# First-layer residual add moved from the vector engine to GpSimd, interleaved with the edge-row gathers

A Trainium2 kernel in raw Bass, reviewed for correctness before it was run.

## The reference

~~~python
import numpy as np
import jax
import jax.numpy as jnp
def _softmax(x, axis=-1):
    return jax.nn.softmax(x, axis=axis)
def _gelu(x):
    return jax.nn.gelu(x, approximate=True)
def _silu(x):
    return jax.nn.silu(x)
def _sigmoid(x):
    return jax.nn.sigmoid(x)
def _layernorm(x, axis=-1, eps=1e-05):
    m = jnp.mean(x, axis=axis, keepdims=True)
    v = jnp.var(x, axis=axis, keepdims=True)
    return (x - m) / jnp.sqrt(v + eps)
def _scatter_add(tgt, idx, src, axis=0):
    return tgt.at[idx].add(src)
def _segment_sum(src, seg, n):
    return jax.ops.segment_sum(src, seg, n)
kernel_name = 'mk_gnn_preln_d2_gnn_r64_73597c'
def setup_inputs(seed: int=0):
    np.random.seed(seed)
    _w = jnp.asarray
    def _rec_inputs():
        import jax
        import jax.numpy as jnp
        _gk = jax.random.key(seed)
        x = -0.000202 + 1 * jax.random.normal(jax.random.fold_in(_gk, 1), (100000, 128), jnp.float32)
        src = jax.random.randint(jax.random.fold_in(_gk, 2), (50000,), 0, 100000, jnp.int32)
        dst = jax.random.randint(jax.random.fold_in(_gk, 3), (50000,), 0, 100000, jnp.int32)
        _o = jnp.argsort(dst, stable=True)
        src = src[_o]
        dst = dst[_o]
        edge_type_200 = jax.random.randint(jax.random.fold_in(_gk, 13), (50000,), 0, 200, jnp.int32)
        return (x, src, dst, edge_type_200)
    x, src, dst, edge_type_200 = _rec_inputs()
    def _L0_gnn_setup():
        import jax, jax.numpy as jnp
        import numpy as np
        N = 50000
        E = 500000
        R = 200
        DIN = 128
        DREL = 128
        DOUT = 128
        SLOPE = 0.01
        key = jax.random.key(seed)
        ks = jax.random.split(key, 6)
        x = jax.random.normal(ks[0], (N, DIN), dtype=jnp.float32)
        relation_embedding = jax.random.normal(ks[1], (R, DREL), dtype=jnp.float32)
        edge_index = jax.random.randint(ks[2], (2, E), 0, N, dtype=jnp.int32)
        edge_type = jax.random.randint(ks[3], (E,), 0, R, dtype=jnp.int32)
        W1 = jax.random.normal(ks[4], (2 * DIN + DREL, DOUT), dtype=jnp.float32) * 0.05
        b1 = jnp.zeros((DOUT,), dtype=jnp.float32)
        w2 = jax.random.normal(ks[5], (DOUT,), dtype=jnp.float32) * 0.05
        return {'x': x, 'relation_embedding': relation_embedding, 'W1': W1, 'b1': b1, 'w2': w2, 'edge_index': edge_index, 'edge_type': edge_type}
    _L0_gnn_all = _L0_gnn_setup()
    _L0_gnn_in = {k: v for k, v in _L0_gnn_all.items() if k in ('relation_embedding', 'W1', 'b1', 'w2')}
    del _L0_gnn_all
    def _L1_gnn_setup():
        import jax, jax.numpy as jnp
        import numpy as np
        N_NODES = 100000
        N_EDGES = 25000
        D_FEAT = 128
        key = jax.random.key(seed)
        k1, k2, k3 = jax.random.split(key, 3)
        feats = jax.random.normal(k1, (N_NODES, D_FEAT), dtype=jnp.float32)
        src = jax.random.randint(k2, (N_EDGES,), 0, N_NODES, dtype=jnp.int64)
        dst = jax.random.randint(k3, (N_EDGES,), 0, N_NODES, dtype=jnp.int64)
        return {'feats': feats, 'src': src, 'dst': dst}
    _L1_gnn_all = _L1_gnn_setup()
    _L1_gnn_in = {k: v for k, v in _L1_gnn_all.items() if k in ()}
    del _L1_gnn_all
    return {'x': x, 'src': src, 'dst': dst, 'edge_type_200': edge_type_200, 'L0_gnn_relation_embedding': _L0_gnn_in['relation_embedding'], 'L0_gnn_W1': _L0_gnn_in['W1'], 'L0_gnn_b1': _L0_gnn_in['b1'], 'L0_gnn_w2': _L0_gnn_in['w2']}
def reference(x, src, dst, edge_type_200, L0_gnn_relation_embedding, L0_gnn_W1, L0_gnn_b1, L0_gnn_w2):
    import jax
    import jax.numpy as jnp
    def _L0_gnn_ref(x, relation_embedding, W1, b1, w2, edge_index, edge_type):
        import jax, jax.numpy as jnp
        import numpy as np
        N = 50000
        E = 500000
        R = 200
        DIN = 128
        DREL = 128
        DOUT = 128
        SLOPE = 0.01
        src, dst = (edge_index[0], edge_index[1])
        n = x.shape[0]
        triple = jnp.concatenate([x[src], x[dst], relation_embedding[edge_type]], axis=1)
        c = triple @ W1 + b1
        b = jax.nn.leaky_relu(c @ w2, SLOPE)
        seg_max = jax.ops.segment_max(b, dst, num_segments=n)
        ex = jnp.exp(b - seg_max[dst])
        denom = jax.ops.segment_sum(ex, dst, num_segments=n)
        alpha = ex / denom[dst]
        out = jax.ops.segment_sum(c * alpha[:, None], dst, num_segments=n)
        return jax.nn.leaky_relu(out, SLOPE)
    def _L1_gnn_ref(feats, src, dst):
        import jax, jax.numpy as jnp
        import numpy as np
        N_NODES = 100000
        N_EDGES = 25000
        D_FEAT = 128
        n_nodes = feats.shape[0]
        msgs = feats[src]
        agg = jax.ops.segment_sum(msgs, dst, num_segments=n_nodes)
        deg = jax.ops.segment_sum(jnp.ones_like(dst, dtype=feats.dtype), dst, num_segments=n_nodes)
        out = jnp.where((deg > 0)[:, None], agg, feats)
        return out
    edge_index = jnp.stack([src, dst])
    h = jnp.maximum(_layernorm(x, axis=-1), 0.0)
    x = x + _L0_gnn_ref(h, L0_gnn_relation_embedding, L0_gnn_W1, L0_gnn_b1, L0_gnn_w2, edge_index, edge_type_200)
    h = jnp.maximum(_layernorm(x, axis=-1), 0.0)
    x = x + _L1_gnn_ref(h, src, dst)
    return x
_drawn_inputs = setup_inputs
def setup_inputs(seed=0):
    import zlib
    import numpy as np
    out = dict(_drawn_inputs(seed))
    spreads = {'L0_gnn_b1': (0.0, 0.1)}
    factors = {'L0_gnn_w2': 6.054}
    for name, (base, spread) in spreads.items():
        noise = np.random.default_rng([zlib.crc32(name.encode()), seed]).standard_normal(out[name].shape)
        drawn = base * np.exp(spread * noise) if base else spread * noise
        out[name] = jnp.asarray(drawn.astype(out[name].dtype))
    for name, factor in factors.items():
        out[name] = (out[name] * factor).astype(out[name].dtype)
    return out
~~~

## The kernel before

This version passed the check below.

Parts that the change does not touch are left out, as marked.

~~~python
import concourse.bass as bass
from concourse import mybir
from contextlib import ExitStack
P = 128
D = 128
GS = 16
BG = 4
NBLK = GS // BG
EPS = 1e-5
SLOPE = 0.01
FAR = float(2.0 ** 100)
SKIP = float(2 ** 20)
OFF = 200.0
def wait(engine, semaphore, value):
    if isinstance(value, int) and value <= 0:
        return
    engine.wait_ge(semaphore, value)
class Steps:
    def __init__(self, engine, semaphore, done):
        self.engine, self.semaphore, self.done = engine, semaphore, done
        self.n = 0
    def mark(self, instruction):
# ... lines 23 to 29 left out
def general_path(nc, ctx, sem, buffers, x, src_e, dst_e, typ_e, out):
    f32, i32, u32 = mybir.dt.float32, mybir.dt.int32, mybir.dt.uint32
    ALU, ACT, AX = mybir.AluOpType, mybir.ActivationFunctionType, mybir.AxisListType.X
    ident, w1a, w1s, ub, relw, R, te_p, c_p, y_p, xe, ae, sel, rows, tiny = buffers
    N, T = x.shape[0], dst_e.shape[1] // P
    NP = -(-N // (GS * P)) * GS * P
    C = D + 1
    full, rest = N // P, N % P
    def table(name, n, m):
        return nc.dram_tensor(name, (n, m), f32, kind="Internal").ap()
# ... lines 40 to 90 left out
    NORM = 9
    def tile_of(e, t):
        return e[:, bass.ds(t * P, P)].rearrange("o (p c) -> (o p) c", p=P)
    def rows_of(a, t, n=P):
        return a[bass.ds(t * P, n), :]
    def gather(into, a, at, n, moved):
        nc.gpsimd.indirect_dma_start(out=into, out_offset=None, in_=a,
                                     in_offset=bass.IndirectOffsetOnAxis(ap=at.bitcast(u32), axis=0),
                                     bounds_check=n, oob_is_err=False).then_inc(moved, 16)
    def scatter(a, at, from_, n, moved):
        nc.gpsimd.indirect_dma_start(out=a, out_offset=bass.IndirectOffsetOnAxis(ap=at.bitcast(u32), axis=0), in_=from_,
                                     in_offset=None, bounds_check=n, oob_is_err=False).then_inc(moved, 16)
    with nc.Block() as block:
# ... lines 104 to 128 left out
    with nc.Block() as block:
        walk, inner, moved = sem("g_messages"), sem("g_messages_dve"), sem("g_messages_moved")
        K, KD = 151, 2 * NORM + 8
        roots = Roots("g_messages", 2)
        @block.sync
        def _(sp):
# ... lines 135 to 141 left out
            sp.wait_ge(walk, K * T + 1)
        @block.gpsimd
        def _(pool):
            last_row, last_rel = nc.gpsimd.to_reg(N - 1), nc.gpsimd.to_reg(R - 1)
            with nc.gpsimd.Fori(0, T) as t:
                pool.wait_ge(walk, K * t + 49)
                pool.sem_inc(turned, 1)
                gather(x_src, x, src_i, last_row, moved)
                gather(x_dst, x, dst_i, last_row, moved)
                gather(gathered, relw_d, typ_i, last_rel, moved)
                gather(best0, max_d, dst_i, last_row, moved)
                pool.wait_ge(moved, 80 * t + 64)
                pool.sem_inc(walk, 64)
# ... lines 155 to 199 left out
    with nc.Block() as block:
        walk, inner, moved = sem("g_sums"), sem("g_sums_dve"), sem("g_sums_moved")
        KS, KSD = 86, 5
        @block.sync
        def _(sp):
# ... lines 205 to 209 left out
            sp.wait_ge(walk, KS * T + 1)
        @block.gpsimd
        def _(pool):
            last_row = nc.gpsimd.to_reg(N - 1)
            with nc.gpsimd.Fori(0, T) as t:
                pool.wait_ge(walk, KS * t + 33)
                pool.sem_inc(turned, 1)
                gather(best0, max_d, dst_i, last_row, moved)
                gather(gathered, sum_d, dst_i, last_row, moved)
                pool.wait_ge(moved, 48 * t + 32)
                pool.sem_inc(walk, 32)
# ... lines 221 to 299 left out
    with nc.Block() as block:
        walk, inner, moved = sem("g_agg"), sem("g_agg_dve"), sem("g_agg_moved")
        KG, KGD = 85, NORM + 3
        roots = Roots("g_agg", 1)
        @block.sync
        def _(sp):
# ... lines 306 to 310 left out
            sp.wait_ge(walk, KG * T + 1)
        @block.gpsimd
        def _(pool):
            last_row = nc.gpsimd.to_reg(N - 1)
            with nc.gpsimd.Fori(0, T) as t:
                pool.wait_ge(walk, KG * t + 33)
                pool.sem_inc(turned, 1)
                gather(x_src, mid_d, src_i, last_row, moved)
                gather(gathered, agg_d, dst_i, last_row, moved)
                pool.wait_ge(moved, 48 * t + 32)
                pool.sem_inc(walk, 32)
# ... lines 322 to 353 left out
    def second_layer(chain, roots, t):
        norm_relu(chain, h_src, x_src, roots, t, 0)
        chain.then(v.tensor_scalar(other, gathered[:, D:C], 0.5, None, ALU.is_lt))
        chain.then(v.scalar_tensor_tensor(h_dst, h_src, other, gathered[:, 0:D], ALU.mult, ALU.add))
        chain.then(v.tensor_tensor(x_dst, x_src, h_dst, ALU.add))
    dense("g_second", mid_d, agg_d, out, NORM + 3, Roots("g_second", 1), second_layer)
UN = 3
UE = 2
NODES = UN * P
SLOTS = UE * P
QU = 4
XS = 13
XE = 16
CR = 32
TB = 3
LB = 8
SB_ = 16
AHEAD = 12
LAG = 23
MID = 192.0
FOREIGN = 400.0
# ... lines 375 to 382 left out
def gnn_two_layers(nc, x, src_e, dst_e, typ_e, rel, w1, b1, w2, out):
    f32, bf16, i32, u32 = mybir.dt.float32, mybir.dt.bfloat16, mybir.dt.int32, mybir.dt.uint32
    ALU, ACT, AX = mybir.AluOpType, mybir.ActivationFunctionType, mybir.AxisListType.X
    N = x.shape[0]
    W = dst_e.shape[1]
    EC = W // P
    CH = EC // 4
    R = rel.shape[0]
    RB = R - P
    C = D + 1
    NU = -(-N // NODES)
    NQ = -(-NU // QU)
    TC = 3
    TU = -(-NU // TC)
    assert TU * TC == NU and TU <= P and UN * NU + 1 <= 1024 and EC % 4 == 0
    REST = N - (NU - 1) * NODES
    assert NU - (NQ - 1) * QU == 1 and P < REST < 2 * P
    starts_d = nc.dram_tensor("starts_d", (1024, 1), i32, kind="Internal").ap()
    scan_d = nc.dram_tensor("scan_d", (NU, 4 * SLOTS), f32, kind="Internal").ap()
    place_d = nc.dram_tensor("place_d", (NU, SLOTS), bf16, kind="Internal").ap()
    types_d = nc.dram_tensor("types_d", (NU, SLOTS), bf16, kind="Internal").ap()
    x1_d = nc.dram_tensor("x1_d", (N, D), f32, kind="Internal").ap()
    ctx = ExitStack()
    with ctx:
        def sb(name, shape, dt):
            return ctx.enter_context(nc.sbuf_tensor(name, shape, dt))
        def pb(name, shape, dt):
            return ctx.enter_context(nc.psum_tensor(name, shape, dt))
        def sem(name):
            return ctx.enter_context(nc.semaphore(name))
        ident = sb("ident", [P, P], f32)
        row = sb("row", [P, NODES], f32)
        col = sb("col", [P, 2], f32)
        colp = sb("colp", [P, UN], f32)
        gbase = sb("gbase", [P, TC], f32)
        fold = sb("fold", [P, 32], f32)
# ... lines 419 to 433 left out
        general = sb("general", [P, 1], i32)
        idx_t = sb("idx_t", [P, UE * NU], u32)
        plc_t = sb("plc_t", [P, UE * NU], f32)
        none_t = sb("none_t", [P, UN * NU], f32)
        xn = sb("xn", [P, XS, QU * UN, D], f32)
        xe = sb("xe", [P, XE, UE, D], f32)
        an = sb("an", [P, 3, UN, D], f32)
        ae = sb("ae", [P, 2, UE, D], f32)
        th = sb("th", [P, 2, 2 * SLOTS], f32)
# ... lines 443 to 447 left out
        sel = sb("sel", [P, 2, NODES + 2 * P], f32)
        lr = sb("lr", [P, 2, UN, D + 2], f32)
        scn = sb("scn", [SB_, 2, 4, SLOTS], f32)
        soft = sb("soft", [SB_, 6, SLOTS], f32)
# ... lines 452 to 454 left out
        LC = LB * (UN + UE)
# ... lines 456 to 482 left out
        def part(n, start=None):
            if start is not None:
                taken[0] = start
            at = taken[0]
            taken[0] += n
            assert taken[0] <= XS * QU * UN * D
            return scratch[:, at:at + n]
        with ExitStack() as ctx1:
# ... lines 491 to 513 left out
            NIN = 7
            block = ctx1.enter_context(nc.Block())
            @block.sync
            def _(sp):
# ... lines 518 to 528 left out
                sp.wait_ge(k_startl, 16)
                sp.dma_start(fs[:, :, 0:3], starts_d[0:UN * NU, :].rearrange("(k p j) o -> p k (j o)", p=TU, j=UN),
                             allow_slow_non_contiguous=True).then_inc(k_startl, 16)
                sp.dma_start(fs[:, :, 3:4], starts_d[UN:UN + UN * NU, :].rearrange("(k p j) o -> p k (j o)", p=TU, j=UN)[:, :, 0:1],
                             allow_slow_non_contiguous=True).then_inc(k_startl, 16)
                sp.wait_ge(k_rows, 1)
# ... lines 535 to 538 left out
                sp.wait_ge(k_out, 48)
            @block.gpsimd
            def _(pool):
                g = nc.gpsimd
                steps = Steps(pool, k_pool, 0)
                g.iota(row[:, :], pattern=[[1, NODES]], base=0, channel_multiplier=0, allow_small_or_imprecise_dtypes=True)
                g.iota(row32[:, :], pattern=[[1, 32]], base=0, channel_multiplier=0, allow_small_or_imprecise_dtypes=True)
                g.iota(col[:, :], pattern=[[P, 2]], base=0, channel_multiplier=1, allow_small_or_imprecise_dtypes=True)
                g.iota(colp[:, :], pattern=[[P, UN]], base=-int(MID), channel_multiplier=1, allow_small_or_imprecise_dtypes=True)
                g.iota(gbase[:, :], pattern=[[TU, TC]], base=0, channel_multiplier=1, allow_small_or_imprecise_dtypes=True)
                g.memset(ident[:, :], 0.0)
# ... lines 550 to 610 left out
            def _(dve):
# ... lines 612 to 675 left out
                steps.then(v.tensor_scalar(fo0, pf, float(NODES), None, ALU.is_ge))
                steps.then(v.scalar_tensor_tensor(fo, pf, 0.0, fo0, ALU.is_lt, ALU.add))
                steps.then(v.scalar_tensor_tensor(far, fo, SKIP, pf, ALU.mult, ALU.add))
                steps.then(v.tensor_scalar(pq, far, FOREIGN, None, ALU.min))
# ... lines 680 to 700 left out
        with nc.If(flag == 0), ExitStack() as ctx2:
            class Layer:
                def __init__(self, n):
# ... lines 704 to 715 left out
                    self.y = sem(f"y_{n}")
                    self.own = sem(f"own_{n}")
                    self.x1 = sem(f"x1_{n}")
            L1, L2 = Layer(1), Layer(2)
            x_in = Ring(sem, "x_in", XS, 32)
            stored = Ring(sem, "stored", XS, 32)
            gathered = Ring(sem, "gathered", XE // QU, 16 * UE * QU)
            tables_in = Ring(sem, "tables_in", TB, 32)
            scn_in = Ring(sem, "scn_in", 2, 16)
            s_turn, s_ev, s_selT, s_oh, s_c, s_cs, s_lr = (sem(name) for name in ("turn", "ev", "selT", "oh", "c", "cs", "lr"))
            s_b, s_bT, s_d, s_w, s_sB, s_wT, s_al, s_soft = (sem(name) for name in ("b", "bT", "d", "w", "sB", "wT", "al", "soft"))
            LNB = [(lo, min(lo + LB, NU)) for lo in range(0, NU, LB)]
            SMB = [(lo, min(lo + SB_, NU)) for lo in range(0, NU, SB_)]
            LN_OF = {u: j for j, (lo, hi) in enumerate(LNB) for u in range(lo, hi)}
            SM_OF = {u: k for k, (lo, hi) in enumerate(SMB) for u in range(lo, hi)}
            LN_END = {hi - 1: j for j, (lo, hi) in enumerate(LNB)}
            SM_END = {hi - 1: k for k, (lo, hi) in enumerate(SMB)}
            def column(u, e):
                return (UE * (u // TU) + e) * TU + u % TU
            def xs_of(L, u):
                slot = (L.first_sb + u // QU) % XS
                return xn[:, slot, u % QU * UN:(u % QU + 1) * UN, :]
            def xe_of(L, u):
                return xe[:, (L.first_unit + u) % XE, :, :]
            def valid(u):
                return 0 <= u < NU
            def parts_of(a, q):
                at = q * QU * NODES
                if q < NQ - 1:
                    half = QU * UN // 2
                    return [(a[at + h * half * P:at + (h + 1) * half * P, :].rearrange("(g p) d -> p g d", p=P),
                             h * half, (h + 1) * half, P) for h in range(2)]
                return [(a[at:at + P, :].rearrange("(g p) d -> p g d", p=P), 0, 1, P),
                        (a[at + P:N, :].rearrange("(g p) d -> p g d", p=REST - P), 1, 2, REST - P)]
            block = ctx2.enter_context(nc.Block())
            @block.sync
            def _(sp):
                def load_x(L, a, q):
                    n = L.first_sb + q
                    if n >= XS:
                        sp.wait_ge(stored.of(n - XS), stored.count(n - XS))
                    if L is L2:
                        sp.wait_ge(stored.of(q), stored.count(q))
                    for rows_, g0, g1, np_ in parts_of(a, q):
                        sp.dma_start(xn[0:np_, n % XS, g0:g1, :], rows_).then_inc(x_in.of(n), 16)
                def load_tables(q):
                    wait(sp, s_selT, QU * (q - TB + 1))
                    wait(sp, s_oh, QU * (q - TB + 1))
                    lo, hi = QU * q, min(QU * (q + 1), NU)
                    sp.sem_inc(L1.row_turns, 1)
                    for to, table in ((plr, place_d), (tyr, types_d)):
                        sp.dma_start(to[:, q % TB, 0:(hi - lo) * SLOTS],
                                     table[lo:hi, :].rearrange("g s -> (g s)").partition_broadcast(P)
                                     ).then_inc(tables_in.of(q), 16)
                def load_scan(k):
                    lo, hi = SMB[k]
                    wait(sp, s_al, k - 1)
                    sp.dma_start(scn[0:hi - lo, k % 2, :, :].rearrange("g a b -> g (a b)"), scan_d[lo:hi, :]).then_inc(scn_in.of(k), 16)
                def store(L, a, q):
                    n = L.first_sb + q
                    sp.wait_ge(L.x1, min(QU * (q + 1), NU))
                    for rows_, g0, g1, np_ in parts_of(a, q):
                        sp.dma_start(rows_, xn[0:np_, n % XS, g0:g1, :]).then_inc(stored.of(n), 16)
                for q in range(5):
                    load_x(L1, x, q)
                for q in range(2):
                    load_tables(q)
                load_scan(0)
                load_scan(1)
                behind = 7
                for t in range(NQ + behind):
                    if t + 2 < NQ:
                        load_tables(t + 2)
                    if t + 5 < NQ:
                        load_x(L1, x, t + 5)
                    if t % 4 == 2 and 2 <= t // 4 + 1 < len(SMB):
                        load_scan(t // 4 + 1)
                    if t >= behind:
                        store(L1, x1_d, t - behind)
                for q in range(5):
                    load_x(L2, x1_d, q)
                behind = 1
                for t in range(NQ + behind):
                    if t + 5 < NQ:
                        load_x(L2, x1_d, t + 5)
                    if t >= behind:
                        store(L2, out, t - behind)
                for n in range(2 * NQ - XS, 2 * NQ):
                    sp.wait_ge(stored.of(n), stored.count(n))
            @block.gpsimd
            def _(pool):
                last_row = nc.gpsimd.to_reg(N - 1)
                def gather(L, a, u):
                    if L.first_unit + u >= XE:
                        before = u - XE
                        if before >= 0:
                            pool.wait_ge(L.nrm, before + 1)
                    pool.sem_inc(L.turns, 1)
                    for e in range(UE):
                        j = column(u, e)
                        nc.gpsimd.indirect_dma_start(out=xe_of(L, u)[:, e, :], out_offset=None, in_=a,
                                                     in_offset=bass.IndirectOffsetOnAxis(ap=idx_t[:, j:j + 1], axis=0),
                                                     bounds_check=last_row, oob_is_err=False
                                                     ).then_inc(gathered.of((L.first_unit + u) // QU), 16)
                for u in range(NU):
                    gather(L1, x, u)
                for n in range(NQ - XS, NQ):
                    pool.wait_ge(stored.of(n), stored.count(n))
                pool.wait_ge(L1.nrm, NU)
                for u in range(NU):
                    gather(L2, x1_d, u)
            OWN, EDGE = slice(0, LB * UN), slice(LB * UN, LC)
            def gather_count(L, q):
                n = L.first_sb + q
                units = sum(min(QU, NU - m % NQ * QU) for m in range(n % (XE // QU), n + 1, XE // QU))
                return 16 * UE * units
            @block.vector
            def _(dve):
                v = nc.vector
                def stats(L, u):
                    if not valid(u):
                        return
                    j = LN_OF[u]
                    n = L.first_sb + u // QU
                    if u % QU == 0:
                        dve.wait_ge(x_in.of(n), x_in.count(n))
                        dve.wait_ge(gathered.of(n), gather_count(L, u // QU))
                    at = u - LNB[j][0]
                    for i in range(UN):
                        v.bn_stats(st[:, j % 2, UN * at + i, :], xs_of(L, u)[:, i, :])
                    for e in range(UE):
                        last = v.bn_stats(st[:, j % 2, LB * UN + UE * at + e, :], xe_of(L, u)[:, e, :])
                    if u in LN_END:
                        ln.mark(last)
                def ln_piece(L, s, piece):
                    j = LN_END.get(s + AHEAD - 1) if piece < 3 else LN_END.get(s + AHEAD - 2)
                    if j is None:
                        return
                    msum, dm, m2, dm2, m2e, t0, t1 = (tiny[:, c, :] for c in range(7))
                    s_ = st[:, j % 2, :, :]
                    r = rstd[:, j % 2, :]
                    lo, hi = LNB[j]
                    if piece == 0:
                        ln.settle()
                        v.tensor_tensor(msum, s_[:, :, 1], s_[:, :, 4], ALU.add)
                        v.tensor_tensor(dm, s_[:, :, 1], s_[:, :, 4], ALU.subtract)
                        ln.mark(v.tensor_tensor(m2, s_[:, :, 2], s_[:, :, 5], ALU.add))
                    if piece == 1:
                        ln.settle()
                        v.scalar_tensor_tensor(dm2, dm, 0.25, dm, ALU.mult, ALU.mult)
                        ln.mark(v.tensor_scalar(m2e, m2, 1.0 / D, EPS, ALU.mult, ALU.add))
                    if piece == 2:
                        ln.settle()
                        v.tensor_tensor(var[:, :], dm2, m2e, ALU.add).then_inc(L.var, 1)
                    if piece == 3:
                        dve.wait_ge(L.rstd0, j + 1)
                        ln.mark(v.tensor_tensor(t0, var[:, :], rstd0[:, :], ALU.mult))
                    if piece == 4:
                        ln.settle()
                        ln.mark(v.scalar_tensor_tensor(t1, t0, -0.5, rstd0[:, :], ALU.mult, ALU.mult))
                    if piece == 5:
                        ln.settle()
                        if j >= 2:
                            dve.wait_ge(L.nrm, LNB[j - 2][1])
                        ln.mark(v.scalar_tensor_tensor(r, t1, 1.5, rstd0[:, :], ALU.add, ALU.mult))
                        if L is L2:
                            ln.settle()
                            k = UN * (hi - lo)
                            ln.mark(v.tensor_tensor(r[:, 0:k], r[:, 0:k], none_t[:, UN * lo:UN * hi], ALU.mult))
                    if piece == 6:
                        ln.settle()
                        v.scalar_tensor_tensor(nbias[:, j % 2, :], msum, -0.5, r, ALU.mult, ALU.mult).then_inc(L.rstd, 1)
                mF, mB, d, w, sF, sB = (soft[:, c, :] for c in range(6))
                def softmax_piece(s, piece):
                    after = {0: 1, 1: 2, 2: 3, 3: 4, 4: 5, 5: 6, 6: 7}[piece]
                    k = SM_END.get(s - after)
                    if k is None:
                        return
                    lo, hi = SMB[k]
                    n = hi - lo
                    reset = scn[0:n, k % 2, :, :]
                    if piece == 0:
                        dve.wait_ge(s_cs, hi)
                        wait(dve, s_bT, k)
                        b = cs[:, lo % CR:lo % CR + n, :, D].rearrange("p u e -> p e u")
                        v.scalar_tensor_tensor(sc[:, :, 0:n], b, SLOPE, b, ALU.mult, ALU.max).then_inc(s_b, 1)
                    if piece == 1:
                        dve.wait_ge(scn_in.of(k), scn_in.count(k))
                        dve.wait_ge(s_bT, k + 1)
                        sm.mark(v.tensor_tensor_scan(mF[0:n, :], reset[:, 0, :], s_p[0:n, 0:SLOTS], -FAR, ALU.add, ALU.max))
                    if piece == 2:
                        sm.settle()
                        sm.mark(v.tensor_tensor_scan(mB[0:n, ::-1], reset[:, 1, ::-1], mF[0:n, ::-1], -FAR, ALU.add, ALU.max))
                    if piece == 3:
                        sm.settle()
                        wait(dve, s_w, k)
                        v.tensor_tensor(d[0:n, :], s_p[0:n, 0:SLOTS], mB[0:n, :], ALU.subtract).then_inc(s_d, 1)
                    if piece == 4:
                        dve.wait_ge(s_w, k + 1)
                        sm.mark(v.tensor_tensor_scan(sF[0:n, :], reset[:, 2, :], w[0:n, :], 0.0, ALU.mult, ALU.add))
                    if piece == 5:
                        sm.settle()
                        wait(dve, s_wT, k)
                        v.tensor_tensor_scan(sB[0:n, ::-1], reset[:, 3, ::-1], sF[0:n, ::-1], 0.0, ALU.mult, ALU.max).then_inc(s_sB, 1)
                    if piece == 6:
                        dve.wait_ge(s_wT, k + 1)
                        wT, sT = (s_p[:, 256 + 32 * c:288 + 32 * c].rearrange("p (e u) -> p e u", u=SB_) for c in range(2))
                        sm.then(v.reciprocal(rc[:, :, 0:n], sT[:, :, 0:n]))
                        v.tensor_tensor(alpha[:, k % 2, :, 0:n], wT[:, :, 0:n], rc[:, :, 0:n], ALU.mult).then_inc(s_al, 1)
                def places(u):
                    if not valid(u):
                        return
                    if u % QU == 0:
                        dve.wait_ge(tables_in.of(u // QU), tables_in.count(u // QU))
                    wait(dve, s_turn, u - 1)
                    p = plr[:, u // QU % TB, u % QU * SLOTS:(u % QU + 1) * SLOTS]
                    to = selT[:, u % 2, :]
                    v.tensor_scalar(to[:, 0:P], p[:, 0:P], colp[:, 0:1], None, ALU.is_equal)
                    for i in (1, 2):
                        last = v.tensor_scalar(to[:, P + (i - 1) * SLOTS:P + i * SLOTS], p, colp[:, i:i + 1], None, ALU.is_equal)
                    last.then_inc(s_selT, 1)
                def kinds(u):
                    if not valid(u):
                        return
                    wait(dve, s_c, u - 1)
                    p = tyr[:, u // QU % TB, u % QU * SLOTS:(u % QU + 1) * SLOTS]
                    for i in range(2):
                        last = v.tensor_scalar(ot[:, u % 2, i, :], p, col[:, i:i + 1], None, ALU.is_equal)
                    last.then_inc(s_oh, 1)
                def select(L, u):
                    if not valid(u):
                        return
                    wait(dve, L.y, u - 1)
                    if L is L1:
                        k = SM_OF[u]
                        if u == SMB[k][0]:
                            dve.wait_ge(s_al, k + 1)
                    for e in range(UE):
                        j = column(u, e)
                        to, r = (sel[:, u % 2, 0:NODES], row[:, :]) if e == 0 else (sel[:, u % 2, NODES:], row[:, P:NODES])
                        if L is L1:
                            last = v.tensor_scalar(to, r, plc_t[:, j:j + 1], alpha[:, k % 2, e, u - SMB[k][0]:u - SMB[k][0] + 1],
                                                   ALU.is_equal, ALU.mult)
                        else:
                            last = v.tensor_scalar(to, r, plc_t[:, j:j + 1], None, ALU.is_equal)
                    last.then_inc(L.sel, 1)
                def slope1(u):
                    if not valid(u):
                        return
                    dve.wait_ge(s_lr, u + 1)
                    y = lr[:, u % 2, :, 0:D]
                    v.scalar_tensor_tensor(y, y, SLOPE, y, ALU.mult, ALU.max).then_inc(L1.own, 1)
                def add1(u):
                    if not valid(u):
                        return
                    dve.wait_ge(L1.own, u + 1)
                    v.tensor_scalar(none_t[:, UN * u:UN * (u + 1)], lr[:, u % 2, :, D + 1], 0.5, None, ALU.is_lt)
                    xs = xs_of(L1, u)
                    v.tensor_tensor(xs, xs, lr[:, u % 2, :, 0:D], ALU.add).then_inc(L1.x1, 1)
                def own2(u):
                    if not valid(u):
                        return
                    dve.wait_ge(L2.nrm, u + 1)
                    xs = xs_of(L2, u)
                    v.tensor_tensor(xs, xs, an[:, u % 3, :, :], ALU.add).then_inc(L2.own, 1)
                def add2(u):
                    if not valid(u):
                        return
                    dve.wait_ge(L2.y, u + 1)
                    dve.wait_ge(L2.own, u + 1)
                    xs = xs_of(L2, u)
                    v.tensor_tensor(xs, xs, y_p[:, u % 2, 0:UN * D].rearrange("p (i d) -> p i d", d=D), ALU.add).then_inc(L2.x1, 1)
                ln, sm = Steps(dve, L1.dve, 0), Steps(dve, s_soft, 0)
                for s in range(-AHEAD, NU + LAG + 2):
                    softmax_piece(s, 6)
                    select(L1, s + 1 - LAG)
                    ln_piece(L1, s, 0)
                    ln_piece(L1, s, 3)
                    places(s + 2)
                    ln_piece(L1, s, 1)
                    ln_piece(L1, s, 4)
                    for piece in range(6):
                        softmax_piece(s, piece)
                    slope1(s - LAG - 1)
                    ln_piece(L1, s, 2)
                    ln_piece(L1, s, 5)
                    kinds(s + 1)
                    ln_piece(L1, s, 6)
                    stats(L1, s + AHEAD)
                    add1(s - LAG - 1)
                dve.wait_ge(L1.x1, NU)
                ln = Steps(dve, L2.dve, 0)
                for s in range(-AHEAD, NU + 1):
                    ln_piece(L2, s, 0)
                    ln_piece(L2, s, 3)
                    select(L2, s + 1)
                    ln_piece(L2, s, 1)
                    ln_piece(L2, s, 4)
                    own2(s + 1)
                    ln_piece(L2, s, 2)
                    ln_piece(L2, s, 5)
                    stats(L2, s + AHEAD)
                    ln_piece(L2, s, 6)
                    add2(s - 1)
            @block.scalar
            def _(act):
                a = nc.scalar.activation
                def roots(L, j):
                    act.wait_ge(L.var, j + 1)
                    a(lnv[:, :], var[:, :], ACT.Ln).then_inc(L.ln, 1)
                    act.wait_ge(L.ln, j + 1)
                    a(rstd0[:, :], lnv[:, :], ACT.Exp, scale=-0.5).then_inc(L.rstd0, 1)
                def norm(L, u):
                    if not valid(u):
                        return
                    j = LN_OF[u]
                    if u == LNB[j][0]:
                        act.wait_ge(L.rstd, j + 1)
                    at = u - LNB[j][0]
                    if L is L1:
                        wait(act, s_turn, u - 1)
                    else:
                        wait(act, L2.y, u - 1)
                        wait(act, L2.own, u - 2)
                    own = an[:, u % (2 if L is L1 else 3), :, :]
                    for i in range(UN):
                        c = UN * at + i
                        a(own[:, i, :], xs_of(L, u)[:, i, :], ACT.Relu, bias=nbias[:, j % 2, c:c + 1], scale=rstd[:, j % 2, c:c + 1])
                    for e in range(UE):
                        c = LB * UN + UE * at + e
                        last = a(ae[:, u % 2, e, :], xe_of(L, u)[:, e, :], ACT.Relu, bias=nbias[:, j % 2, c:c + 1],
                                 scale=rstd[:, j % 2, c:c + 1])
                    last.then_inc(L.nrm, 1)
                def turned(u):
                    if not valid(u):
                        return
                    act.wait_ge(s_turn, u + 1)
                    wait(act, s_c, u - 1)
                    a(th[:, u % 2, :], t_p[:, u % 2, :], ACT.Copy).then_inc(s_ev, 1)
                def messages(u):
                    if not valid(u):
                        return
                    act.wait_ge(s_c, u + 1)
                    wait(act, L1.y, u - CR + 1)
                    a(cs[:, u % CR, :, 0:C], c_p[:, u % 2, 0:UE * C].rearrange("p (e c) -> p e c", c=C), ACT.Copy).then_inc(s_cs, 1)
                def slopes(u):
                    if not valid(u):
                        return
                    act.wait_ge(L1.y, u + 1)
                    wait(act, L1.x1, u - 1)
                    a(lr[:, u % 2, :, :].rearrange("p i c -> p (i c)"), y_p[:, u % 2, 0:UN * (D + 2)], ACT.Copy).then_inc(s_lr, 1)
                def exponentials(k):
                    n = SMB[k][1] - SMB[k][0]
                    act.wait_ge(s_d, k + 1)
                    wait(act, s_wT, k)
                    a(soft[0:n, 3, :], soft[0:n, 2, :], ACT.Exp).then_inc(s_w, 1)
                nc.scalar.preload_act_table_set("natural_log_exp_and_others")
                for s in range(-AHEAD, NU + LAG + 1):
                    turned(s + 1)
                    norm(L1, s + 2)
                    messages(s)
                    slopes(s - LAG)
                    if s + AHEAD - 1 in LN_END:
                        roots(L1, LN_END[s + AHEAD - 1])
                    if s - 4 in SM_END:
                        exponentials(SM_END[s - 4])
                for s in range(-AHEAD, NU):
                    norm(L2, s + 2)
                    if s + AHEAD - 1 in LN_END:
                        roots(L2, LN_END[s + AHEAD - 1])
            @block.tensor
            def _(pe):
                mm, tr = nc.tensor.matmul, nc.tensor.transpose
                def turn(u):
                    if not valid(u):
                        return
                    pe.wait_ge(L1.nrm, u + 1)
# ... lines 1093 to 1102 left out
                def messages(u):
                    if not valid(u):
                        return
                    pe.wait_ge(s_ev, u + 1)
# ... lines 1107 to 1118 left out
                def aggregate(L, u):
                    if not valid(u):
                        return
                    pe.wait_ge(L.sel, u + 1)
# ... lines 1123 to 1126 left out
                    else:
                        pe.wait_ge(L.nrm, u + 1)
                        wait(pe, L.x1, u - 1)
                        width = D
                        of = [ae[:, u % 2, e, :] for e in range(UE)]
                    one = sel[:, u % 2, :]
                    for i in range(UN):
                        to = y_p[:, u % 2, i * width:(i + 1) * width]
                        last = mm(to, one[:, i * P:(i + 1) * P], of[0], start=True, stop=i == 0)
# ... lines 1136 to 1145 left out
                def weights_to_columns(k):
# ... lines 1147 to 1153 left out
                    last.then_inc(s_wT, 1)
                for s in range(-AHEAD, NU + LAG + 1):
                    turn(s + 1)
                    messages(s)
                    aggregate(L1, s - LAG)
                    if s - 1 in SM_END:
                        scores_to_rows(SM_END[s - 1])
                    if s - 6 in SM_END:
                        weights_to_columns(SM_END[s - 6])
                for s in range(NU):
                    aggregate(L2, s)
        with nc.Else(), ExitStack() as ctx3:
            general_path(nc, ctx3, sem, general_buffers, x, src_e, dst_e, typ_e, out)
def kernel(x, src, dst, edge_type_200, L0_gnn_relation_embedding, L0_gnn_W1, L0_gnn_b1, L0_gnn_w2):
# ... lines 1168 to 1178 left out
    args = [nc.dram_tensor(f"in_{k}", a.shape, mybir.dt.from_np(a.dtype), kind="ExternalInput").ap() for k, a in arrays.items()]
    out = nc.dram_tensor("out", x.shape, mybir.dt.float32, kind="ExternalOutput").ap()
# ... lines 1181 to 1184 left out
~~~

## The change

The first layer's residual add, `xs + lr`, is taken off the vector queue and issued from GpSimd, which otherwise only launches gathers while this layer runs. The adds trail the gathers by `behind = XE + LAG + 1` trips, so that gathers keep running ahead of the units whose results are ready. The `none_t` mask is now computed in `slope1`, beside the leaky ReLU. `L1.own` hands a unit from the vector engine to GpSimd, and `L1.x1` announces the finished sum as before.

~~~diff
--- before.py
+++ after.py
@@ -816,10 +816,18 @@
                         nc.gpsimd.indirect_dma_start(out=xe_of(L, u)[:, e, :], out_offset=None, in_=a,
                                                      in_offset=bass.IndirectOffsetOnAxis(ap=idx_t[:, j:j + 1], axis=0),
                                                      bounds_check=last_row, oob_is_err=False
                                                      ).then_inc(gathered.of((L.first_unit + u) // QU), 16)
-                for u in range(NU):
-                    gather(L1, x, u)
+                def add1(u):
+                    pool.wait_ge(L1.own, u + 1)
+                    xs = xs_of(L1, u)
+                    nc.gpsimd.tensor_tensor(xs, xs, lr[:, u % 2, :, 0:D], ALU.add).then_inc(L1.x1, 1)
+                behind = XE + LAG + 1
+                for u in range(NU + behind):
+                    if u < NU:
+                        gather(L1, x, u)
+                    if u >= behind:
+                        add1(u - behind)
                 for n in range(NQ - XS, NQ):
                     pool.wait_ge(stored.of(n), stored.count(n))
                 pool.wait_ge(L1.nrm, NU)
                 for u in range(NU):
@@ -962,17 +970,11 @@
                 def slope1(u):
                     if not valid(u):
                         return
                     dve.wait_ge(s_lr, u + 1)
+                    v.tensor_scalar(none_t[:, UN * u:UN * (u + 1)], lr[:, u % 2, :, D + 1], 0.5, None, ALU.is_lt)
                     y = lr[:, u % 2, :, 0:D]
                     v.scalar_tensor_tensor(y, y, SLOPE, y, ALU.mult, ALU.max).then_inc(L1.own, 1)
-                def add1(u):
-                    if not valid(u):
-                        return
-                    dve.wait_ge(L1.own, u + 1)
-                    v.tensor_scalar(none_t[:, UN * u:UN * (u + 1)], lr[:, u % 2, :, D + 1], 0.5, None, ALU.is_lt)
-                    xs = xs_of(L1, u)
-                    v.tensor_tensor(xs, xs, lr[:, u % 2, :, 0:D], ALU.add).then_inc(L1.x1, 1)
                 def own2(u):
                     if not valid(u):
                         return
                     dve.wait_ge(L2.nrm, u + 1)
@@ -1001,9 +1003,8 @@
                     ln_piece(L1, s, 5)
                     kinds(s + 1)
                     ln_piece(L1, s, 6)
                     stats(L1, s + AHEAD)
-                    add1(s - LAG - 1)
                 dve.wait_ge(L1.x1, NU)
                 ln = Steps(dve, L2.dve, 0)
                 for s in range(-AHEAD, NU + 1):
                     ln_piece(L2, s, 0)
~~~

## The check

The check is the build for the chip, then a run in the instruction-level simulator with its race detector on. The run must end, and the outputs must be finite and agree with the reference within bounds. The ways it can end:

A. it passes
B. a data race: two accesses to the same memory (SBUF, PSUM or DRAM) that nothing orders, a PSUM bank conflict among them
C. a semaphore race: a wait that different increments can meet, or an increment or clear that is not ordered with a wait and can change what the wait sees
D. deadlock or hang: instructions wait on each other for ever, whether the build finds the cycle, the simulator stops, or the run times out
E. NaN or inf turns up in an output or on the way
F. wrong values: finite, but they differ from the reference by more than the check allows
G. a read of memory that was never written or still holds another tile's data, or an access out of bounds
H. the build refuses the kernel: no space, an operand or instruction that the hardware rules do not allow, or a check of the builder such as low-precision accumulation
I. the chip stops the program with an error

## The review, before the run

Sizes used: N = 100000, so NU = 261, NQ = 66, and `behind` = 16 + 23 + 1 = 40.

**Counts.** The Pool loop runs 301 trips and `add1` receives 0..260, once each. `L1.x1` therefore ends at 261, as `dve.wait_ge(L1.x1, NU)` and the last `store` need. `slope1` raises `L1.own` once per unit, so `wait_ge(L1.own, u + 1)` is always met. Each of the two semaphores has one incrementing engine and only monotone waits.

**Deadlock, the place of least trust.** Pool is in order, so an add can now delay gathers and a gather can delay adds.
- `lr` reuse: ACT `slopes(v)` runs at ACT step v+23 and waits for `add1(v-2)`, at Pool trip v+38. That trip first issues `gather(v+38)`, which waits for `norm(v+22)`, at ACT step v+20. This is three steps earlier on the same queue. Its `rstd` comes at vector step v+19 or earlier, which needs only `slope1(v-5)`.
- Gathers: `stats(u0)` at a superblock start is at vector step u0-12 and needs gathers through u0+3. Pool has by then passed `add1(u0-38)`, whose `own` is raised at vector step u0-14. The margin is two steps.
- Loads of x: `load_x(q)` follows `store(q-13)`, which needs `add1(4q-49)`, at Pool trip 4q-9. That trip waits for `norm(4q-25)`, at ACT step 4q-27. The load is wanted at vector step 4q-12.
- Tables: `load_tables(q)` follows `store(q-10)`, which needs `add1(4q-37)`, at trip 4q+3. That needs `norm(4q-13)` and the `own` of vector step 4q-13. `places(4q)` is at step 4q-2.
- Start: `add1(0)` is at trip 40 behind `gather(40)`, which needs `norm(24)` at ACT step 22. `slopes(2)` wants it at step 25.
- End: trips 261..300 issue no gathers and drain the adds before Pool waits on `stored`.

**Buffer `xn`.** Pool writes it after `own`. `own` follows `s_lr`, which follows ACT `norm(u)` in ACT's order, and `norm` itself depended on `stats(u)`. Both earlier readers are therefore finished. `store` waits on `L.x1`, and the reload of the slot waits on `stored`.

**Buffer `lr`.** ACT writes it, `slope1` reads column D+1 and rewrites 0:D, and Pool reads 0:D after `own`. ACT's next write of that half has `wait(act, L1.x1, u - 1)`, which proves `add1(u-2)`. The vector read of column D+1 now precedes the instruction that raises `own`, so the same chain covers it.

**Buffer `none_t`.** Its write precedes the `own` increment in vector order. Layer 2 reads it after `dve.wait_ge(L1.x1, NU)`. The chain vector, `own`, Pool, `x1`, vector closes the same-engine read after write.

**The dropped vector self-wait on `own`.** Its direct purpose was the read of `lr` after the in-place write, which now crosses engines. The layer-norm chain has its own `ln.settle()` and ACT handshakes. Softmax has `sm.settle()` and `s_w`, `s_wT`, `s_al`. Nothing else relied on it.

**Second-layer entry.** `sel`, `an` and `y_p` are reused after `x1` reaches NU, which still implies that all first-layer aggregates and ACT copies are done.

**Engine rules.** The Trainium skill's GPSIMD Engine Reference allows an elementwise `tensor_tensor` there but no PSUM operand. Both inputs and the output are fp32 SBUF, start at partition 0 and have shape [128, 3, 128]. That page also warns that consecutive Pool instructions do not synchronise the cores. Each core here touches only its own partitions and successive adds touch different units, so no hazard follows. The shared port with the vector engine costs time only.

**Numerics and initialisation.** It is the same fp32 add on the same bytes, including the partly filled last unit. No new memory is read.

Chances: A 89%, B 3%, C 1%, D 4%, E 0.5%, F 1%, G 0.5%, H 1%, I 0%.

Forecast: A.

## The result

The version passed the check. It also gave the right result on a Trainium2 chip.

## An earlier try

An earlier version of this change deadlocked:

~~~text
DeadlockException: Deadlock detected!
simulate(): machine quiescent with 18 timeline(s) still parked — deadlock:
  core 0 I-14582: parked on SemWait { wait: SyncWait { sync_type: semaphore, id: 125, ant_name: Some("x1_1"), wait_mode: sem_ge_imm, wait_value: Some(1), wait_reg: None }, receive_overhead_ns: 8 }
  core 0 I-14584: parked on DeviceAcquire { device: Engine { engine: Activation, component: WAIT_STAGE }, role: OTHER, parts: DeviceParts { mask: 65535, mode: 0 } }
  core 0 I-1803: parked on SemWait { wait: SyncWait { sync_type: semaphore, id: 121, ant_name: Some("nrm_1"), wait_mode: sem_ge_imm, wait_value: Some(29), wait_reg: None }, receive_overhead_ns: 8 }
  core 0 I-21107: parked on SemWait { wait: SyncWait { sync_type: semaphore, id: 121, ant_name: Some("nrm_1"), wait_mode: sem_ge_imm, wait_value: Some(29), wait_reg: None }, receive_overhead_ns: 12 }
  core 0 I-4755: parked on SemWait { wait: SyncWait { sync_type: semaphore, id: 179, ant_name: Some("lr"), wait_mode: sem_ge_imm, wait_value: Some(3), wait_reg: None }, receive_overhead_ns: 7 }
[cut]
~~~

From that version to this one:

~~~diff
--- before.py
+++ after.py
@@ -815,19 +815,19 @@
                         j = column(u, e)
                         nc.gpsimd.indirect_dma_start(out=xe_of(L, u)[:, e, :], out_offset=None, in_=a,
                                                      in_offset=bass.IndirectOffsetOnAxis(ap=idx_t[:, j:j + 1], axis=0),
                                                      bounds_check=last_row, oob_is_err=False
                                                      ).then_inc(gathered.of((L.first_unit + u) // QU), 16)
                 def add1(u):
                     pool.wait_ge(L1.own, u + 1)
                     xs = xs_of(L1, u)
                     nc.gpsimd.tensor_tensor(xs, xs, lr[:, u % 2, :, 0:D], ALU.add).then_inc(L1.x1, 1)
-                behind = XE + 2 + LAG + 3
+                behind = XE + LAG + 1
                 for u in range(NU + behind):
                     if u < NU:
                         gather(L1, x, u)
                     if u >= behind:
                         add1(u - behind)
                 for n in range(NQ - XS, NQ):
                     pool.wait_ge(stored.of(n), stored.count(n))
                 pool.wait_ge(L1.nrm, NU)
                 for u in range(NU):
~~~

## Which parts matter

Each of these was run through the same check:

- the change without its part at lines 820 to 821 (from `for u in range(NU):`) of the kernel before: deadlocked ("DeadlockException: Deadlock detected! / simulate(): machine quiescent with 18 timeline(s) still parked — deadlock: /   core 0 I-14060: parked on SemWait { wait: SyncWait { sync_type: semaphore, id: 125, ant_name: Some("x1_1"), wait_mode: sem_ge_imm, wait_value: Some(1), wait_reg: None }, receive_overhead_ns: 8 }")
- the change without its part at lines 966 to 974 (from `y = lr[:, u % 2, :, 0:D]`) of the kernel before: read memory that it had not written, or went out of bounds ("RuntimeError: Attempt to read data for sbuf tensor none_t (id: 30) accessed memory that's uninitialized")

## Why

The risk lies in the trip distance `behind = XE + LAG + 1`, which is 16 + 23 + 1 = 40. GpSimd is now one in-order queue carrying both gathers and adds, so each can hold up the other.

**Too far behind: the ACT cycle.**
- `gather(u)` waits `pool.wait_ge(L.nrm, before + 1)` with `before = u - XE`.
- On ACT, step s issues `norm(L1, s + 2)` and later `slopes(s - LAG)`. `slopes(2)` therefore stands in step 25, with `wait(act, L1.x1, u - 1)` asking for 1.
- On GpSimd, `add1(0)` stands in trip `behind`, after that trip's gather.

In the earlier try `behind` was 16 + 2 + 23 + 3 = 44. `gather(44)` needs `nrm` at 29, that is `norm(28)`, which stands in ACT step 26 behind `slopes(2)` in step 25. `slopes(2)` needs `add1(0)`, which stands behind `gather(44)`. The printed deadlock agrees: a wait for `x1_1` at 1, two waits for `nrm_1` at 29 (by the code `turn(28)` on the tensor queue asks for the same value as `gather(44)`), and a wait for `lr` at 3, the value that `slope1(2)` asks for. The tool does not name the queue of each, so that pairing comes from the code.

With 40, `gather(40)` needs `norm(24)`, in ACT step 22, three steps ahead of `slopes(2)`. For every u the distances are the same. By this count 43 is the largest value that avoids the cycle, since `norm` precedes `slopes` within a step. Values 41 to 43 were not run.

**Too close: the gather side.** `stats(u0)` at a superblock start is in vector step u0 - 12 and needs gathers through u0 + 3. GpSimd reaches that gather only past `add1(u0 - 38)`, whose `own` comes from `slope1` in vector step u0 - 14. That leaves two steps. By this count a value below 38 closes a cycle through the vector queue; this was not run.

**Who raises `x1`.** With the GpSimd part left out, nothing adds, and the run stopped on a wait for `x1_1` at 1. Those adds are therefore the only first-layer source of `x1`. In the full change each of 261 units is added once, which meets `dve.wait_ge(L1.x1, NU)`.

**The mask.** `none_t` used to be written in the vector engine's `add1`. With the `slope1` part left out, the old `add1` is still defined but no longer called, and the check reported that `none_t` was uninitialized. The line `v.tensor_scalar(none_t[...], ...)` in `slope1` replaces that write.

Its place matters too. It stands ahead of the instruction that raises `own`, so the chain `own`, GpSimd add, `x1`, ACT `slopes(u + 2)` covers the read of column `D + 1` before ACT rewrites that half of `lr`. Put after that instruction, the read would no longer be covered by this chain; not run.

**`xn` and `lr` across engines.** The GpSimd add waits `pool.wait_ge(L1.own, u + 1)`, so it reads `lr` after the in-place slope. `own` follows `s_lr`, which ACT raises after its own `norm(u)` read of `xn`. `store` waits on `L.x1`, and the slot's reload waits on `stored`. The race detector reported nothing.

**Not settled.** Speed is not shown. The two-step gather margin rests on the count alone, since no run tried a smaller `behind`.

## On a chip

The version also gave the right result on a Trainium2 chip. A simulator pass by itself would leave open whether GpSimd's cores stay ordered, since the Trainium skill's GPSIMD Engine Reference says that consecutive Pool instructions are no barrier between cores. By the code, each add reads and writes the same partitions and successive adds touch different units, so no add depends on such a barrier.

## The review in hindsight

The forecast was right, and the deciding step was the one placed under "the place of least trust". The line "`add1(0)` is at trip 40 behind `gather(40)`, which needs `norm(24)` at ACT step 22. `slopes(2)` wants it at step 25" describes the path on which the earlier try deadlocked.

The "three steps earlier" found for `lr` reuse is the real margin: four more trips, 44, put `norm(28)` in step 26, one step past `slopes(2)`. The review also worked the opposite side, the gathers held up by adds, and found two steps there.

Its `none_t` paragraph checked order, while the run with the `slope1` part left out showed the plainer point that this write is now the only one. The review's counts of increments implied as much for `x1`. It did not turn its margins into a range for `behind`, which would have shown how narrow the choice is.

## What to carry to other kernels

When work moves onto an in-order queue that already carries waits, write down for each new wait its trip and what stands before it on that queue, then do the same on the queue that should release it. A lag constant can have both an upper and a lower limit; here 40 passes and 44 deadlocks, because a gather placed ahead of an add waits for work queued behind the add's consumer. When a helper is removed from one engine, list every tile and semaphore it wrote and find each one's new writer: both parts left out above failed for want of one.
